# A change to a kernel

A Trainium2 kernel in raw Bass. Each change is traced through the code before it is run; then its result is given, and at the end why.

## The inputs

From the reference program:

~~~python
kernel_name = 'mk_adaln_d1_jaxref_r8_2eb056'
~~~

The reference program's inputs, by name, type and shape:

~~~text
L0_attn_x: float32 [2, 1024, 128]
L0_attn_W_dq: float32 [128, 32]
L0_attn_W_uq: float32 [32, 128]
L0_attn_W_dkv: float32 [128, 32]
L0_attn_W_uk: float32 [32, 128]
L0_attn_W_uv: float32 [32, 128]
L0_attn_W_o: float32 [128, 128]
L0_ffn_Wr1: float32 [128, 32]
L0_ffn_br1: float32 [32]
L0_ffn_Wr2: float32 [32, 8]
L0_ffn_br2: float32 [8]
L0_ffn_Ws1: float32 [128, 512]
L0_ffn_bs1: float32 [512]
L0_ffn_Ws2: float32 [512, 128]
L0_ffn_bs2: float32 [128]
L0_ffn_We1: float32 [8, 128, 512]
L0_ffn_be1: float32 [8, 512]
L0_ffn_We2: float32 [8, 512, 128]
L0_ffn_be2: float32 [8, 128]
L0_c: float32 [2, 128]
L0_wmod: float32 [128, 768]
~~~

## The kernel

This version passes the check below. Parts that the changes do not touch are left out, as marked.

~~~python
from contextlib import ExitStack
import concourse.bass as bass
from concourse import mybir
ALU = mybir.AluOpType
ACT = mybir.ActivationFunctionType
AX_X = mybir.AxisListType.X
F32 = mybir.dt.float32
BF16 = mybir.dt.bfloat16
U32 = mybir.dt.uint32
I32 = mybir.dt.int32
P = 128
LOWEST = -3.0e38
ONES2 = 1.0019378662109375
EPS = 1e-5
HQ = 4
DK = 8
VW = 32
CROSS = 72
HALF = 512
QW = HQ * HALF
NBUF = 5
def max_units():
    out = []
    for c in range(2):
        for i in range(4 * c, 4 * c + 4):
            w = P * (i - 4 * c + 1)
            n = HALF // w if w < 384 else 1
            if c:
                out += [(c, i, h, 1, 0, HALF, False, 0) for h in range(HQ)]
            out += [(c, i, h, n, HALF * c, w, True, c) for h in range(0, HQ, n)]
    return out
def score_units():
    out = []
    for c in range(2):
        for j in range(4 * c + 4):
# ... lines 36 to 38 left out
            out += [(c, j, h, n, q0, w, P * j == q0) for h in range(0, HQ, n)]
# ... lines 40 to 83 left out
def attention_order(tasks):
# ... lines 85 to 129 left out
    order += [("begin", 0, 0), ("half", 3, 0), ("half", 3, 1), ("first", 0, 0), UPS[0], UPS[1]]
    for i in range(ROUTED):
# ... lines 132 to 134 left out
        if i in LISTS:
            order += [("list", LISTS[i][0], part) for part in LISTS[i][1]]
# ... lines 137 to 144 left out
def unit_banks(units, turned_out):
    last_of, held, prior = {}, [], []
    last, chain, ring = False, 0, 0
    after = units.index(turned_out)
    lent = None
    for a, (kind, t, k) in enumerate(units):
        last = last or kind == "half"
# ... lines 152 to 170 left out
def adaln_layer(nc, x, cT, wmod, wdqT, wdkvT, wuq, wuk, wuv, wo, wr1, br1, wr2, br2,
                ws1, ws2, bs2, we1, we2, be2, b1T, out):
    B, S, C = x.shape
    assert (B, S, C) == (2, 1024, 128)
    NT = B * S // P
# ... lines 176 to 178 left out
    NQ = 16 // HQ
# ... lines 180 to 208 left out
    with ExitStack() as ctx:
# ... lines 210 to 236 left out
        after = sb("after", [P, HQ, P], BF16)
# ... lines 238 to 253 left out
        eps = sb("eps", [P, NT], F32)
        hT = sb("hT", [P, NT * P], F32)
        parts = sb("parts", [P, 2, 3, NT * P], BF16)
        valt = sb("valt", [P, NT, C], F32)
        S3 = sb("S3", [P, 3, 2, HQ * S], BF16)
        vb = sb("vb", [P, 2, 8, HQ, VW], F32)
        pr = sb("pr", [P, NBUF, HQ, HALF], F32)
        mxp = sb("mxp", [P, 2, 2, HQ, 4], F32)
        negm = sb("negm", [P, 2, HQ * 4], F32)
        negr = sb("negr", [P, 2, HQ * 4], F32)
        neg3 = sb("neg3", [P, 2, 3, HQ * 4], BF16)
        negT = sb("negT", [3 * HQ * 4, 2, P], BF16)
        osb = sb("osb", [P, 2, 512], F32)
        r1 = osb
        rden = sb("rden", [P, 2, 4, HQ], F32)
        attn = sb("attn", [P, NT, C], F32)
        xn = attn
        raw = [attn[:, 4 * k:4 * k + 4, :].rearrange("p n c -> p (n c)") for k in (2, 3)] + [
            hT[:, HALF * k:HALF * k + HALF] for k in range(2)]
        gsgn, gabs = (raw[k].rearrange("p (k b c) -> p k b c", k=2, b=B) for k in range(2))
        ones3 = pr[0:3, NBUF - 1, 0, 0:HALF // 2].bitcast(BF16)
        aT = [hT[:, 1024:1536], hT[:, 1536:2048], hT[:, 1536:2048], osb[:, 0, :]]
        sT = [[pr[:, c, f, :] for f in range(NF)] for c in range(4)]
        weights = S3[:, 0:2, :, :].rearrange("p s a n -> p (s a n)").bitcast(F32).rearrange("p (e n) -> p e n", e=NE)
        free = parts[:, :, :, :].rearrange("p a b n -> p (a b n)")
        yk = free[:, 0:4 * NT * C].bitcast(F32).rearrange("p (n k c) -> p n k c", k=2, c=C)
        late = S3[:, 2, :, :].rearrange("p a n -> p (a n)").bitcast(F32)
        acc = late[:, 0:NT * C].rearrange("p (n c) -> p n c", c=C)
        yst = late[:, 2048:2048 + ROWS * C].rearrange("p (n c) -> p n c", c=C)
        xrow = sb("xrow", [P, XR, ROWW], F32)
        xTg = sb("xTg", [P, 2, C], F32)
        yout = attn
        junk = valt[:, :, :].rearrange("p n c -> p (n c)")[:, 0:(NE + SPARE) * ROWW].rearrange("p (r c) -> p r c", c=ROWW)
        junki = junk.bitcast(I32)
        rowsk = free[:, 0:2 * 16 * ROWW].bitcast(F32).rearrange("p (g n k c) -> p g n k c", g=2, n=4, k=2)
        rowski = free[:, 0:2 * 16 * ROWW].bitcast(I32).rearrange("p (g n k c) -> p g n k c", g=2, n=4, k=2)
        wcur = vb[:, :, :, :, :].rearrange("p a j h c -> p a (j h c)")
        hid = pr[:, 4, 0:2, :]
        h2T = hT
        r1T = free[0:33, 8192:8192 + 2 * NT * P].bitcast(F32)
        rowm = free[:, 6400:6400 + 4 * B * C].bitcast(F32).rearrange("p (k b c) -> p k b c", k=2, b=B)
        lg = sb("lg", [P, NT, NE], F32)
        gt = sb("gt", [P, NT, NE], F32)
        pg = sb("pg", [P, NT, 2], F32)
        gsm = sb("gsm", [P, NT], F32)
        top = sb("top", [P, NT, 8], F32)
        topi = sb("topi", [P, NT, 8], U32)
        topf = sb("topf", [P, NT, 2], F32)
        tw = sb("tw", [P, NT, 2], F32)
        sel = sb("sel", [P, 4, 2, 4, NE], F32)
        chosen = sb("chosen", [P, 5 * NE], BF16)
        upper = sb("upper", [P, P], BF16)
        ones = sb("ones", [P, P], BF16)
        carry = sb("carry", [P, NE], F32)
        place = sb("place", [P, 4, NE], F32)
        place1 = sb("place1", [P, 2, 4, NE], F32)
        rowi = sb("rowi", [P, 4, 2, 4], I32)
        at_e = sb("at_e", [P, NE + 1], F32)
        upto = sb("upto", [P, NE, NE], F32)
        numt = sb("numt", [P, max(TILES)], F32)
        full_e = sb("full_e", [P, NE], F32)
        more_e = sb("more_e", [P, NE], F32)
        below = sb("below", [P, NE, NE], F32)
        ends_e = sb("ends_e", [P, NE], F32)
        gap_e = sb("gap_e", [P, NE], F32)
        took_e = sb("took_e", [P, NE], F32)
        past = sb("past", [P, max(TILES), NE], F32)
        pastw = sb("pastw", [P, max(TILES), NE], F32)
        tile_e = sb("tile_e", [P, max(TILES)], F32)
        tile_q = sb("tile_q", [P, max(TILES)], F32)
        tile_i = sb("tile_i", [P, ROUTED], I32)
        tile_r = sb("tile_r", [P, ROUTED], I32)
        rowz = sb("rowz", [P, NE], I32)
        idle = sb("idle", [P, 256], F32)
        bcur = sb("bcur", [P, FREE, NF], F32)
        turned = sb("turned", [P, 2], F32)
        sh_up = sb("sh_up", [P, FF], F32)
        sh_dn = sb("sh_dn", [P, NF, C], F32)
        NH = HQ * NQ
        kd = nc.dram_tensor("k_parts", [B, NQ, DK, 3, HQ + 1, S], BF16, kind="Internal").ap()
# ... lines 334 to 340 stand in the diff
            shift_ready yk_in0 yk_in1 yk_in2 yk_in3 bg_ready chosen_ready rowmod_ready h2_ready
            xt_ready xt_done up_w down_w hid_ready y_done
            const_ready pad_ready chain_v chain_p chain_a cs_ready csb_ready comp_ready wqkv_ready mod_ready mod_done r1b_ready ones_ready
            var_ready std_ready xn_ready xT_ready hT_ready qk_ready hi_ready r1_ready mid_ready lo_ready
            v_ready v_done aux_ready aux_free negm_ready neg3_ready score_ready exp_done
            vb_ready pv_done o_done var2_ready
            xn2_ready gx_ready up_ready dn_ready acc_done y_ready wog_ready
            act_free rowm_ready gs_ready""".split()
        s = {n: sem(n) for n in names}
        x_in = [s[f"x_in{k}"] for k in range(4)]
        parts_out = [s["parts_out0"], s["parts_out1"]]
        s_in = [s[f"s_in{k}"] for k in range(3)]
        rows_in = [s[f"rows_in{k}"] for k in range(XR)]
        sent = [s[f"sent{k}"] for k in range(4)]
        y_stored = [s[f"y_stored{k}"] for k in range(ROWS)]
        yk_in = [s[f"yk_in{k}"] for k in range(4)]
        block = ctx.enter_context(nc.Block())
        QK = [(b, kq, half) for b in range(B) for half in range(2) for kq in range(2)]
        done = lambda b, kq, half: QK.index((b, kq, half)) + 1
        qk_bank = [bank[2], oacc[:, 0, :], oacc[:, 1, :]]
        STATS = [slice(0, 4), slice(4, 8), slice(8, 16)]
        def freed(x):
            return (s["act_free"] if x in ON_ACT else s["aux_free"], FREED[x])
        def score_bank(g):
            return bank[(WIDE + (g - WIDE) % 4) % 3 if (g - WIDE) % 4 < 3 else 3] if g >= WIDE else bank[g % RING]
        def place_of(t):
            return (t + 1) % 3, t // NQ, t % NQ
        @block.sync
        def _(sp):
            xv = x.rearrange("b (n p) c -> p (b n) c", p=P)
            def load_x(g):
                sp.dma_start(x_sb[:, 4 * g:4 * g + 4, :], xv[:, 4 * g:4 * g + 4, :]).then_inc(x_in[g], 16)
            load_x(0)
            for dst, src in ((wd_sb[:, 0, :], wdqT), (wd_sb[:, 1, :], wdkvT), (wu_sb[:, 0, :], wuq),
                             (wu_sb[:, 1, :], wuk), (wu_sb[:, 2, :], wuv)):
                sp.dma_start(dst, src).then_inc(s["wq_in"], 16)
            for g in range(1, 4):
                load_x(g)
            sp.dma_start(wo_sb[:, :], wo).then_inc(s["wo_in"], 16)
            sp.wait_ge(s["ones_ready"], 1)
            for r3 in range(3):
                sp.dma_start(S3[CROSS:CROSS + 3, r3, 0, :].rearrange("r (m n) -> r m n", n=HALF),
                             ones3.unsqueeze(1).broadcast_to([3, HQ * S // HALF, HALF])).then_inc(s["ones_out"], 16)
            def store_first(half):
                cols = slice(HALF * half, HALF * half + HALF)
                for kq in range(2):
                    for part in range(3):
# ... lines 388 to 394 stand in the diff
                    sp.wait_ge((s["hi_ready"], s["mid_ready"], s["lo_ready"])[part], done(b, 0, 1))
                    sp.dma_start(kd[b, u0:NQ, :, part, 0:HQ, :].rearrange("u d h n -> (u d) h n"),
                                 parts[DK * HQ * u0:P, 0, part, b * S:(b + 1) * S]).then_inc(parts_out[b], 16)
                for part in range(3):
                    sp.wait_ge((s["hi_ready"], s["mid_ready"], s["lo_ready"])[part], done(b, 1, 1))
                    for c in range(2):
                        cols = slice(b * S + HALF * c, b * S + HALF * c + HALF)
                        sp.dma_start(qd[b, c, part, u0:NQ, :, :, :].rearrange("u d h n -> (u d h) n"),
                                     parts[DK * HQ * u0:P, 1, part, cols]).then_inc(parts_out[b], 16)
            def load_k(t, cols, sem):
                r3, b, u = place_of(t)
                src = kd[b, u, :, :, 0:HQ, cols].rearrange("d a h n -> (d a) h n")
                for a in range(3):
                    sp.dma_start(S3[24 * a:24 * a + 24, r3, 0, :].rearrange("r (h n) -> r h n", h=HQ)[:, :, cols],
                                 src).then_inc(sem, 16)
            def load_q(t, c, sem):
                r3, b, u = place_of(t)
                for a in range(3):
                    src = qd[b, c, a, u].rearrange("d h n -> d (h n)")
                    sp.dma_start(S3[24 * a:24 * a + 24, r3, 1, QW * c:QW * c + QW],
                                 src.unsqueeze(1).broadcast_to([DK, 3, QW])).then_inc(sem, 16)
            def load(t):
                r3, b, _ = place_of(t)
                sp.wait_ge(parts_out[b], 16 * 9)
                if t >= 3:
                    sp.wait_ge(s["score_ready"], NU * (t - 2))
                load_k(t, slice(0, S), s_in[r3])
                for c in range(2):
                    load_q(t, c, s_in[r3])
            def neg_rows(t, c):
                r3, _, _ = place_of(t)
                sp.wait_ge(*freed(("turn", t, c)))
                sp.dma_start(S3[CROSS:CROSS + 3, r3, 1, QW * c:QW * c + QW].rearrange("r (s q) -> r s q", q=P),
                             negT[:, c, :]).then_inc(s["negrow"], 16)
            for c in range(2):
# ... lines 430 to 437 stand in the diff
            neg_rows(0, 1)
            load(2)
            sp.wait_ge(x_in[3], 16)
            for dst, src in ((wr1_sb[:, :], wr1), (br1_sb[:, :], br1), (wr2_sb[0:32, :], wr2),
                             (wr2_sb[32:33, :], br2),
                             (be2_sb[:, :, :], be2.unsqueeze(0).broadcast_to([P, NE, C])),
                             (bs2_sb[:, :], bs2.broadcast_to([P, C])),
                             (b1_sb[:, :], b1T), (sh_up[:, :], ws1),
                             (sh_dn[:, :, :], ws2.rearrange("(f p) c -> p f c", p=P))):
                sp.dma_start(dst, src).then_inc(s["w2_in"], 16)
            for t in range(1, T):
                for c in range(2):
                    neg_rows(t, c)
                    if t == 2 and c == 0:
                        store_parts(1)
                if t + 2 < T:
                    load(t + 2)
            sp.wait_ge(s["score_ready"], NU * (T - 1))
            sp.dma_start(weights[:, :, 0:FF], we1.rearrange("e c f -> c e f")).then_inc(s["ew_in"], 16)
            for f in range(NF):
                sp.dma_start(weights[:, :, FF + C * f:FF + C * f + C],
                             we2.rearrange("e (f p) c -> f p e c", p=P)[f]).then_inc(s["ew_in"], 16)
            def load_rows(i):
                phase = max(p for p in range(3) if FIRST_TILE[p] <= i)
                if i == FIRST_TILE[phase]:
                    sp.wait_ge(s["list_ready"], phase + 1)
                    for g in range((0, 2, 3)[phase], phase + 2):
                        sp.wait_ge(sent[g], 16 * 8)
                    if phase == 2:
                        sp.wait_ge(s["filled"], 16 * (NE + 1))
                if i >= XR:
                    sp.wait_ge(y_stored[(i - XR) % ROWS], 16 * ((i - XR) // ROWS + 1))
                at = sp.value_load(tile_r[0:1, i:i + 1], min_val=0, max_val=P * (NE * REGION + SPARE - 1))
                sp.dma_start(xrow[:, i % XR, :], xd[bass.ds(at, P), :]).then_inc(rows_in[i % XR], 16)
            sp.wait_ge(s["blank_ready"], 1)
            sp.dma_start(xd[NE * REGION * P:, :].rearrange("(d p) c -> p d c", p=P),
                         junk[:, NE:, :]).then_inc(s["filled"], 16)
            for i in range(FIRST_TILE[2]):
                load_rows(i)
            sp.wait_ge(s["rowz_ready"], 1)
            for e in range(NE):
                at = sp.value_load(rowz[0:1, e:e + 1], min_val=0, max_val=P * (NE * REGION - 1))
                sp.dma_start(xd[bass.ds(at, P), :], junk[:, e, :]).then_inc(s["filled"], 16)
            for i in range(FIRST_TILE[2], ROUTED):
                load_rows(i)
            for j in range(ROWS):
                sp.wait_ge(y_stored[j], 16 * len(range(j, ROUTED, ROWS)))
            for g in range(4):
                sp.dma_start(yk[:, 4 * g:4 * g + 4, :, :],
                             yd[0:2 * TOK, :].rearrange("(p n k) c -> p n k c", n=NT, k=2)[:, 4 * g:4 * g + 4, :, :]
                             ).then_inc(yk_in[g], 16)
            yv = out.rearrange("b (n p) c -> p (b n) c", p=P)
            for g in range(4):
                sp.wait_ge(s["y_ready"], g + 1)
                sp.dma_start(yv[:, 4 * g:4 * g + 4, :], yout[:, 4 * g:4 * g + 4, :]).then_inc(s["y_out"], 16)
            sp.wait_ge(s["y_out"], 64)
        @block.gpsimd
        def _(pool):
            link = [0]
            def chained(ins):
                link[0] += 1
                ins.then_inc(s["chain_p"], 1)
                pool.wait_ge(s["chain_p"], link[0])
            chained(pool.memset(ident[:, :], 0.0))
            chained(pool.affine_select(out=ident[:, :], in_=ident[:, :], compare_op=ALU.not_equal, fill=1.0,
                                       base=0, pattern=[[-1, P]], channel_multiplier=1))
            pool.tensor_copy(identb[:, :], ident[:, :]).then_inc(s["const_ready"], 1)
            chained(pool.memset(after[:, :, :], 0.0))
            pool.affine_select(out=after[:, :, :], in_=after[:, :, :], compare_op=ALU.is_ge, fill=LOWEST,
                               base=0, pattern=[[0, HQ], [1, P]], channel_multiplier=-1).then_inc(s["const_ready"], 1)
            chained(pool.memset(later[:, :], 0.0))
            pool.affine_select(out=later[:, HALF - P:HALF], in_=later[:, HALF - P:HALF], compare_op=ALU.is_ge,
                               fill=LOWEST, base=0, pattern=[[-1, P]], channel_multiplier=1).then_inc(s["const_ready"], 1)
            pool.memset(mxp[:, :, :, :, :], LOWEST).then_inc(s["const_ready"], 1)
            pool.iota(iota8[:, :], pattern=[[1, NE]], base=0, channel_multiplier=0,
                      allow_small_or_imprecise_dtypes=True).then_inc(s["const_ready"], 1)
            chained(pool.memset(ones3[:, :].bitcast(F32), ONES2))
            pool.sem_inc(s["ones_ready"], 1)
            pool.wait_ge(s["const_ready"], 5)
            def low(n, r):
                b, kq, half = QK[n]
                cols = slice(b * S + 512 * half, b * S + 512 * half + 512)
                pool.wait_ge(s["mid_ready"], n + 1)
                pool.tensor_tensor(parts[:, kq, 2, cols], r, parts[:, kq, 1, cols],
                                   ALU.subtract).then_inc(s["lo_ready"], 1)
                pool.wait_ge(s["lo_ready"], n + 1)
            def residue(n):
                b, kq, half = QK[n]
                cols = slice(b * S + 512 * half, b * S + 512 * half + 512)
                pool.wait_ge(*freed(("proj", n, 0)))
                pool.wait_ge(s["hi_ready"], n + 1)
                pool.tensor_tensor(raw[n % 4], raw[n % 4], parts[:, kq, 0, cols],
# ... lines 530 to 533 left out
            chained(pool.memset(vb[:, :, :, :, DK:DK + 1], 1.0))
# ... lines 535 to 559 left out
            def values(t):
                _, b, u = place_of(t)
# ... lines 562 to 567 left out
                src = valt[:, 8 * b:8 * b + 8, HQ * DK * u:HQ * DK * u + HQ * DK]
                pool.tensor_copy(vb[:, t % 2, :, :, 0:DK],
                                 src.rearrange("p j (h d) -> p j h d", h=HQ)).then_inc(s["vb_ready"], 1)
# ... lines 571 to 584 left out
            def scaled_rows(g):
# ... lines 586 to 592 left out
                chained(pool.tensor_tensor(own[:, :, 0, 0:C], xn[:, 4 * g:4 * g + 4, :],
                                           rowm[:, 1, g // 2:g // 2 + 1, :].broadcast_to([P, 4, C]), ALU.mult))
                pool.iota(rowski[:, g % 2, :, :, C], pattern=[[2, 4], [1, 2]], base=8 * g, channel_multiplier=2 * NT)
            def second_rows(g):
                own = rowsk[:, g % 2, :, :, :]
                chained(pool.tensor_tensor(own[:, :, 1, 0:C], own[:, :, 0, 0:C],
                                           rowm[:, 0, g // 2:g // 2 + 1, :].broadcast_to([P, 4, C]), ALU.add))
            def first_rows(g):
                own = rowsk[:, g % 2, :, :, :]
                pool.tensor_tensor(own[:, :, 0, 0:C], own[:, :, 0, 0:C],
                                   rowm[:, 0, g // 2:g // 2 + 1, :].broadcast_to([P, 4, C]), ALU.add).then_inc(s["h2_ready"], 1)
# ... lines 604 to 607 left out
            def add_bias(g):
                b = g // 2
                tiles = slice(4 * g, 4 * g + 4)
                pool.tensor_tensor(x_sb[:, tiles, :], x_sb[:, tiles, :],
                                   bg[:, b:b + 1, :].broadcast_to([P, 4, C]), ALU.add).then_inc(s["x3_ready"], 1)
# ... lines 613 to 657 left out
                            scaled_rows(g)
                        elif step == NORM_AT + 11:
                            second_rows(g)
                        elif step == NORM_AT + 13:
                            first_rows(g)
                        elif step == NORM_AT + 15:
                            add_bias(g)
                    norms = [(g, step + 1) for g, step in norms if step < NORM_AT + 15]
                    for n, step in split:
                        if step == RES_AT:
                            residue(n)
                        elif step == LOW_AT:
                            low(n, raw[n % 4])
                    split = [(n, step + 1) for n, step in split if step < LOW_AT]
                    at = NU * t + k
                    if sends and sends[0][0] <= at:
                        pool.wait_ge(s["score_ready"], at)
                        send(*sends.pop(0)[1])
                elif kind == "pf" and t < 2:
                    first = max([at + SEND_LAG] + [x[0] + SEND_EVERY for x in sends])
                    sends += [(first + SEND_EVERY * m, (t, m // 2, m % 2)) for m in range(8)]
                elif kind == "pf" and t == 2:
                    sends += [(0, (t, m // 2, m % 2)) for m in range(8)]
                elif kind == "pf":
                    for m in range(8):
                        send(t, m // 2, m % 2)
                    add_bias(t)
                elif kind == "tail":
                    for _ in range(min(2, len(sends))):
                        send(*sends.pop(0)[1])
                    scatter(t)
        @block.scalar
        def _(act):
            act.dma_start(cT_sb[:, :], cT).then_inc(s["c_in"], 16)
            act.dma_start(wmod_sb[:, 0:2 * C], wmod[:, 0:2 * C]).then_inc(s["wm_in0"], 16)
            act.dma_start(wmod_sb[:, 2 * C:], wmod[:, 2 * C:]).then_inc(s["wm_in1"], 16)
            act.wait_ge(s["c_in"], 16)
            act.activation(cs[:, :], cT_sb[:, :], ACT.Silu).then_inc(s["cs_ready"], 1)
            def root(k):
                ns = STATS[k]
                act.wait_ge(s["var_ready"], k + 1)
                act.activation(std[:, ns], var[:, ns], ACT.Sqrt).then_inc(s["std_ready"], 1)
            def h_out(g):
                act.wait_ge(s["xT_ready"], g + 1)
                if g == 0:
                    act.wait_ge(s["mod_done"], 1)
                act.activation(hT[:, 512 * g:512 * g + 512], bank[g % 2], ACT.Identity,
                               bias=modT[:, 0, g // 2:g // 2 + 1],
                               scale=scl[:, 0, g // 2:g // 2 + 1]).then_inc(s["hT_ready"], 1)
            def hi(n):
                b, kq, half = QK[n]
                if n < 4:
                    act.wait_ge(s["qk_ready"], n + 1)
                else:
                    act.wait_ge(*freed(("proj", n, 0)))
                act.activation(parts[:, kq, 0, b * S + 512 * half:b * S + 512 * half + 512],
                               qk_bank[n % 3] if n < 4 else raw[n % 4], ACT.Copy).then_inc(s["hi_ready"], 1)
            def mid(n):
                b, kq, half = QK[n]
                if n < 4:
                    act.wait_ge(s["r1_ready"], n + 1)
                else:
                    act.wait_ge(s["r1b_ready"], n - 3)
                act.activation(parts[:, kq, 1, b * S + 512 * half:b * S + 512 * half + 512], r1[:, n % 2, :] if n < 4 else raw[n % 4],
                               ACT.Copy).then_inc(s["mid_ready"], 1)
            def v_out(g):
                act.wait_ge(s["v_ready"], g + 1)
                act.activation(
                    valt[:, 4 * g:4 * g + 4, :], bank[g].rearrange("p (n c) -> p n c", n=4),
                    ACT.Copy).then_inc(s["v_done"], 1)
            root(0)
            h_out(0)
            root(1)
            hi(0)
            hi(1)
            mid(0)
            mid(1)
            h_out(1)
            root(2)
            hi(2)
# ... lines 738 to 743 stand in the diff
                act.activation(xn[:, n, :], x_sb[:, n, :], ACT.Identity, bias=shift[:, n:n + 1], scale=rst[:, n:n + 1]
                               ).then_inc(s["xn_ready"], 1)
# ... lines 746 to 751 stand in the diff
                c, j, h, n, q0, w, _ = SCORE[k]
                g = NU * t + k
                group = NG * t + GROUPS.index((c, j))
                if h == 0 and group >= NBUF:
                    act.wait_ge(s["pv_done"], group - NBUF + 1)
                act.wait_ge(s["score_ready"], g + 1)
                src = score_bank(g)[:, 0:n * w].rearrange("p (h n) -> p h n", h=n)
                at = q0 - HALF * c
                act.activation(pr[:, group % NBUF, h:h + n, at:at + w], src, ACT.Exp,
                               scale=float(DK) ** -0.5).then_inc(s["exp_done"], 1)
            def o_out(t, c):
                act.wait_ge(s["pv_done"], NG * t + LAST_GROUP[c] + 1)
                if t >= 1:
                    act.wait_ge(s["aux_ready"], PLACE["out", t - 1, c] + 1)
                for cols in ([slice(0, 256), slice(256, 512)] if (t, c) == (T - 1, 1) else [slice(0, 512)]):
                    act.activation(osb[:, c, cols], oacc[:, c, cols], ACT.Copy).then_inc(s["o_done"], 1)
            def raw_out(n, a):
                act.wait_ge(s["aux_ready"], a + 1)
                act.activation(raw[n % 4], unit[a], ACT.Copy).then_inc(s["act_free"], 1)
            def value_out(g, a):
                act.wait_ge(s["aux_ready"], a + 1)
                act.activation(valt[:, 4 * g:4 * g + 4, :], unit[a].rearrange("p (n c) -> p n c", n=4),
                               ACT.Copy).then_inc(s["act_free"], 1)
            def attn_turned(g, h, a):
                n, w = span(g, h)
                act.wait_ge(s["aux_ready"], a + 1)
                act.activation(aT[g][:, P * n - 512 * g:P * (n + w) - 512 * g], unit[a][:, 0:P * w],
                               ACT.Copy).then_inc(s["act_free"], 1)
            def hidden_turned(g, h, a):
                n, w = span(g, h)
                act.wait_ge(s["aux_ready"], a + 1)
                act.wait_ge(s["lo_ready"], 8)
                act.activation(h2T[:, P * n:P * (n + w)], unit[a][:, 0:P * w], ACT.Identity,
                               bias=modT[:, 3, g // 2:g // 2 + 1],
                               scale=scl[:, 1, g // 2:g // 2 + 1]).then_inc(s["act_free"], 1)
            def router_relu(g, h, a):
                n, w = span(g, h)
                act.wait_ge(s["aux_ready"], a + 1)
                act.wait_ge(s["pad_ready"], 1)
                act.activation(r1T[0:32, P * n:P * (n + w)], unit[a][0:32, 0:P * w], ACT.Relu,
                               bias=br1_sb[:, 0:1]).then_inc(s["act_free"], 1)
            shared_bias = b1_sb[:, NF * NE:NF * NE + NF]
            def up_silu(c, f, a):
                act.wait_ge(s["aux_ready"], a + 1)
                act.activation(sT[c][f], unit[a], ACT.Silu, bias=shared_bias[:, f:f + 1]).then_inc(s["act_free"], 1)
            def x_copy(i):
                act.wait_ge(s["xt_ready"], i + 1)
                act.activation(xTg[:, i % 2, :], mx[:, 1, 0:P], ACT.Copy).then_inc(s["xt_done"], 1)
            def silu_tile(i):
                act.wait_ge(s["up_ready"], i + 1)
                if i >= 2:
                    act.wait_ge(s["dn_ready"], i - 1)
                for f in range(NF):
                    ins = act.activation(hid[:, i % 2, P * f:P * f + P], sc[:, i % 2, P * f:P * f + P], ACT.Silu,
                                         bias=bcur[:, i % FREE, f:f + 1])
                ins.then_inc(s["hid_ready"], 1)
            weighed = []
            split = []
            for kind, t, k in ORDER:
                if kind == "score":
                    exps(t, k)
                    for n, step in split:
                        if step == HI_AT:
                            hi(n)
                        elif step == MID_AT:
                            mid(n)
                    split = [(n, step + 1) for n, step in split if step < MID_AT]
                    if weighed and weighed[0][0] <= NU * t + k:
                        o_out(*weighed.pop(0)[1])
                    at = NU * t + k
                elif kind == "proj":
                    raw_out(t, PLACE[kind, t, k])
                    split.append((t, 0))
                elif kind == "val":
                    value_out(t, PLACE[kind, t, k])
                elif kind == "weigh" and k in LAST_GROUP:
                    weighed.append((at + 1, (t, LAST_GROUP.index(k))))
                elif kind == "out" and weighed and weighed[0][1] == (t, k):
                    o_out(*weighed.pop(0)[1])
                elif (kind, t, k) in ON_ACT:
# ... lines 832 to 840 left out
                elif kind == "begin":
                    o_out(*weighed.pop(0)[1])
                    x_copy(0)
                    act.wait_ge(s["w2_in"], 16 * 9)
# ... lines 845 to 865 left out
        def _(dve):
# ... lines 867 to 894 left out
            def residue(n):
                b, kq, half = QK[n]
# ... lines 897 to 899 left out
                dve.tensor_tensor(r1[:, n % 2, :], qk_bank[n % 3],
                                  parts[:, kq, 0, b * S + 512 * half:b * S + 512 * half + 512],
# ... lines 902 to 931 left out
            def mod_out(a):
# ... lines 933 to 935 left out
                for b in range(B):
                    ins = dve.tensor_copy(csB[:, b, :], cs[:, b:b + 1].broadcast_to([P, P]))
                ins.then_inc(s["csb_ready"], 1)
            def gates_out(a):
# ... lines 940 to 948 left out
                dve.wait_ge(s["wo_in"], 16)
# ... lines 950 to 952 left out
                dve.wait_ge(s["w2_in"], 16 * 9)
                dve.tensor_tensor(bg[:, :, :], gB[:, 1, :, :], bs2_sb[:, :].unsqueeze(1).broadcast_to([P, B, C]),
# ... lines 955 to 972 left out
            def second_stats(g, part):
                if part == 0 or g == 3:
                    dve.wait_ge(*freed(("wo", g, part if g == 3 else 0)))
                for n in range(4 * g + 2 * part, 4 * g + 2 * part + 2):
# ... lines 977 to 1021 left out
            def best_index(g, part):
                for n in range(4 * g + 2 * part, 4 * g + 2 * part + 2):
# ... lines 1024 to 1046 left out
            def neg_out(t, c, a):
                dve.wait_ge(s["aux_ready"], a + 1)
                if t >= 1:
                    dve.wait_ge(s["negrow"], 16 * (2 * t + c - 1))
                dve.tensor_copy(negT[:, c, :], unit[a][0:3 * HQ * 4, 0:64].bitcast(BF16)).then_inc(s["aux_free"], 1)
# ... lines 1052 to 1055 left out
            def part_out(t, c, i, w, a):
                _, b, u = place_of(t)
                dve.wait_ge(s["aux_ready"], a + 1)
                ps = unit[a][:, 0:P * w].rearrange("p (i h c) -> p i h c", i=w, h=HQ)
                chained(dve.reciprocal(rden[:, c, i:i + w, :], ps[:, :, :, DK]))
                dst = attn[:, 8 * b + 4 * c + i:8 * b + 4 * c + i + w, HQ * DK * u:HQ * DK * u + HQ * DK]
                dve.tensor_tensor(dst.rearrange("p i (h c) -> p i h c", h=HQ), ps[:, :, :, 0:DK],
                                  rden[:, c, i:i + w, :].unsqueeze(3).broadcast_to([P, w, HQ, DK]),
                                  ALU.mult).then_inc(s["aux_free"], 1)
            def choose(g):
                ns = slice(4 * g, 4 * g + 4)
                chained(dve.tensor_copy(topf[:, ns, :], topi[:, ns, 0:2]))
                chained(dve.tensor_tensor(sel[:, g], iota8[:, :].unsqueeze(1).unsqueeze(1).broadcast_to([P, 2, 4, NE]),
                                          topf[:, ns, :].rearrange("p n k -> p k n").unsqueeze(3).broadcast_to([P, 2, 4, NE]),
# ... lines 1070 to 1072 left out
            def slots_of(g, a):
# ... lines 1074 to 1077 left out
                chained(dve.tensor_tensor(place[:, :, :], pfx[:, 0:4, :], carry[:, :].unsqueeze(1).broadcast_to([P, 4, NE]),
                                          ALU.add))
                dve.tensor_tensor(carry[:, :], carry[:, :], pfx[:, 4, :], ALU.add).then_inc(s["aux_free"], 1)
                chained(dve.tensor_tensor(place1[:, :, :, :], place[:, :, :].unsqueeze(1).broadcast_to([P, 2, 4, NE]), sel[:, g],
# ... lines 1082 to 1089 left out
            def tile_list(p, part):
                n, at = TILES[p], FIRST_TILE[p]
                if part == 0:
                    half = (1 - P) / (2 * P) if p < 2 else (P - 1) / (2 * P)
                    chained(dve.tensor_scalar(full_e[:, :], carry[:, :], 1.0 / P, half, ALU.mult, ALU.add))
# ... lines 1095 to 1097 left out
                elif part == 1:
                    chained(dve.tensor_tensor(below[:, :, :], more_e[:, :].unsqueeze(1).broadcast_to([P, NE, NE]),
                                              upto[:, :, :], ALU.mult))
                    chained(dve.tensor_reduce(ends_e[:, :], below[:, :, :], AX_X, ALU.add))
                    chained(dve.tensor_tensor(past[:, 0:n, :], numt[:, 0:n].unsqueeze(2).broadcast_to([P, n, NE]),
                                              ends_e[:, :].unsqueeze(1).broadcast_to([P, n, NE]), ALU.is_ge))
                elif part == 2:
                    chained(dve.tensor_tensor(pastw[:, 0:n, :], past[:, 0:n, :],
                                              gap_e[:, :].unsqueeze(1).broadcast_to([P, n, NE]), ALU.mult))
# ... lines 1107 to 1119 left out
            def shared_out(c, a):
                gate = gB[:, 1, c // 2:c // 2 + 1, :].broadcast_to([P, 4, C])
# ... lines 1122 to 1130 left out
            def up_copy(i):
                if i == 0:
                    dve.wait_ge(s["ew_in"], 16 * (NF + 1))
# ... lines 1134 to 1145 left out
            def y_out(i):
# ... lines 1147 to 1151 left out
            def gate_sums():
                chained(dve.tensor_tensor(gt[:, :, :], lg[:, :, :], top[:, :, 0:1].broadcast_to([P, NT, NE]), ALU.subtract))
# ... lines 1154 to 1158 left out
            for kind, t, k in ORDER:
# ... lines 1160 to 1233 left out
                elif kind == "half":
# ... lines 1235 to 1251 left out
                elif kind == "tail":
                    y_out(t)
# ... lines 1254 to 1263 left out
            for g in range(4):
                tiles = slice(4 * g, 4 * g + 4)
                gate = gB[:, 1, g // 2:g // 2 + 1, :].broadcast_to([P, 4, C])
# ... lines 1267 to 1274 left out
        def _(pe):
# ... lines 1276 to 1282 left out
            pe.wait_ge(s["wm_in0"], 16)
# ... lines 1284 to 1287 left out
            pe.wait_ge(s["wq_in"], 80)
# ... lines 1289 to 1300 left out
            def project_to(dst, n):
                b, kq, half = QK[n]
                return pe.matmul(dst, wqkv[:, 1 - kq, :], hT[:, b * S + 512 * half:b * S + 512 * half + 512],
# ... lines 1304 to 1341 left out
            def mod_late(a):
                pe.wait_ge(s["wm_in1"], 16)
# ... lines 1344 to 1356 left out
            def max_scores(t, k, a):
                c, i, h0, n, k0, w, diagonal, _ = MAXU[k]
                r3, _, _ = place_of(t)
# ... lines 1360 to 1363 left out
                if t == 0 and k in (0, LAST_MAX[0] + 1):
                    pe.wait_ge(s[f"first_in{c}"], 16 * 6)
                dst = unit[a]
                for m in range(n):
                    q = QW * (i // 4) + HALF * (h0 + m) + P * (i % 4)
                    kk = S * (h0 + m) + k0
                    ins = pe.matmul(dst[:, w * m:w * m + w], S3[0:CROSS, r3, 1, q:q + P],
                                    S3[0:CROSS, r3, 0, kk:kk + w], start=(m == 0), stop=True,
                                    skip_group_check=(m > 0))
                ins.then_inc(s["aux_ready"], 1)
            def turn_max(t, c, a):
                pe.wait_ge(s["neg3_ready"], 2 * t + c + 1)
                ring_free(a)
                pe.transpose(unit[a][0:3 * HQ * 4, 0:64].bitcast(BF16),
                             neg3[:, c, :, :].rearrange("p a c -> p (a c)"), identb[:, :]).then_inc(s["aux_ready"], 1)
            def score_unit(t, k):
                c, j, h0, n, q0, w, diagonal = SCORE[k]
                r3, _, _ = place_of(t)
# ... lines 1382 to 1386 left out
                if g == 0:
                    pe.wait_ge(s["ones_out"], 48)
                    pe.wait_ge(s["hT_ready"], 4)
                    pe.wait_ge(s["r1_ready"], 4)
                if k == FIRST_SCORE[c]:
                    pe.wait_ge(s["negrow"], 16 * (2 * t + c + 1))
                dst = score_bank(g)
                for m in range(n):
                    kk = S * (h0 + m) + P * j
                    q = QW * c + HALF * (h0 + m) + q0 - HALF * c
                    ins = pe.matmul(dst[:, w * m:w * m + w], S3[0:CROSS + 3, r3, 0, kk:kk + P],
                                    S3[0:CROSS + 3, r3, 1, q:q + w], start=(m == 0), stop=True,
# ... lines 1399 to 1403 left out
            def weigh(t, k):
# ... lines 1405 to 1414 left out
                for h in range(HQ):
# ... lines 1416 to 1439 left out
            def attn_turn(g, h, a):
                n, w = span(g, h)
                pe.wait_ge(*freed(("half", 3, h) if g == 3 else ("out", NQ * (g // 2) + NQ - 1, g % 2)))
# ... lines 1443 to 1464 left out
            def route(g, h, a):
                n, w = span(g, h)
                pe.wait_ge(s["w2_in"], 16 * 9)
# ... lines 1468 to 1536 left out
            def fill(dst, n):
                for _ in range(n):
                    pe.matmul(dst, identb[:, :], parts[:, 0, 0, 0:HALF], start=True, stop=True)
            pe.wait_ge(s["mod_done"], 1)
            pe.wait_ge(s["r1_ready"], 4)
            for kind, t, k in ORDER:
# ... lines 1543 to 1567 left out
                elif kind == "half":
# ... lines 1569 to 1599 left out
def kernel(**inputs):
# ... lines 1601 to 1608 left out
    by_dim = lambda v: v.reshape(v.shape[0], -1, HQ, DK).swapaxes(2, 3).reshape(v.shape)
    data = {
        "x": a["attn_x"], "cT": a["c"].T, "wmod": a["wmod"], "wdqT": a["attn_W_dq"].T, "wdkvT": a["attn_W_dkv"].T,
        "wuq": by_dim(a["attn_W_uq"]), "wuk": by_dim(a["attn_W_uk"]), "wuv": a["attn_W_uv"], "wo": a["attn_W_o"],
        "wr1": a["ffn_Wr1"], "br1": a["ffn_br1"].reshape(-1, 1), "wr2": a["ffn_Wr2"], "br2": row(a["ffn_br2"]),
        "ws1": a["ffn_Ws1"], "ws2": a["ffn_Ws2"], "bs2": row(a["ffn_bs2"]), "we1": a["ffn_We1"], "we2": a["ffn_We2"],
        "be2": a["ffn_be2"], "b1T": biases.transpose(2, 0, 1).reshape(128, -1),
# ... lines 1616 to 1626 left out
~~~

## The check

Each version is built for the chip and then run in the instruction-level simulator with its race detector on. The run must end, and the outputs must be finite and agree with the reference within bounds. A version can fail by a data race, a semaphore race, a deadlock, NaN or inf, wrong values, a read of memory that it has not written, or a refusal by the build. The simulator fills memory that was never written with NaN and refuses most reads of bytes that still belong to an earlier tile. The race detector takes semaphore waits and drains, with what follows from them, as order. Queue order serves between TensorE's matmuls and transposes, except in the row-tile case below; on another engine it does not order a compute instruction's write after an earlier compute instruction's read, whatever the distance. It also counts as data races, when nothing orders them, two engines on one PSUM bank and 32-partition quadrant, reads included; two matmuls from different row tiles of one tiling mode into one bank and quadrant; and two Pool instructions in which different Q7 cores both read or both write the same 16 partitions, the cores being counted from each operand's start partition. A wait on an engine's compute instruction covers its earlier compute instructions. Most reads of SBUF or PSUM bytes last written under another tensor's name are refused, padding included.

## Change 1, to the kernel above

~~~diff
--- before.py
+++ after.py
@@ -334,7 +334,7 @@
         qd = nc.dram_tensor("q_parts", [B, 2, 3, NQ, DK, HQ, HALF], BF16, kind="Internal").ap()
         xd = nc.dram_tensor("slot_rows", [(NE * REGION + SPARE) * P, ROWW], F32, kind="Internal").ap()
         yd = nc.dram_tensor("token_results", [2 * TOK + (NE + SPARE) * P, C], F32, kind="Internal").ap()
-        names = """x_in0 x_in1 x_in2 x_in3 c_in wm_in0 wm_in1 wq_in wo_in w2_in k_out q_out parts_out0 parts_out1 ones_out first_in0 first_in1 s_in0 s_in1 s_in2 negrow y_out ew_in
+        names = """x_in0 x_in1 x_in2 x_in3 c_in wm_in0 wm_in1 wq_in wo_in w2_in k_out q_out q_out1 parts_out0 parts_out1 ones_out first_in0 first_in1 s_in0 s_in1 s_in2 negrow y_out ew_in
             rows_in0 rows_in1 rows_in2 rows_in3 rows_in4 rows_in5 rows_in6 rows_in7 rows_in8 rows_in9 rows_in10 rows_in11 rows_in12 rows_in13 rows_in14 rows_in15
             y_stored0 y_stored1 y_stored2 y_stored3 y_stored4 y_stored5 y_stored6 y_stored7 y_stored8 y_stored9 y_stored10 y_stored11 y_stored12 y_stored13 y_stored14 y_stored15 y0_ready
             blank_ready filled rowz_ready x3_ready sent0 sent1 sent2 sent3 rowi_ready list_ready tile_ready
@@ -388,7 +388,8 @@
                         sp.wait_ge((s["hi_ready"], s["mid_ready"], s["lo_ready"])[part], done(0, kq, half))
                         dst = qd[0, half, part, 0] if kq else kd[0, 0, :, part, 0:HQ, cols]
                         sp.dma_start(dst,
-                                     parts[0:HQ * DK, kq, part, cols]).then_inc(s[("k_out", "q_out")[kq]], 16)
+                                     parts[0:HQ * DK, kq, part, cols]
+                                     ).then_inc(s[("q_out1" if half else "q_out") if kq else "k_out"], 16)
             def store_parts(b):
                 u0 = 0 if b else 1
                 for part in range(3):
@@ -430,8 +431,6 @@
                 store_first(c)
                 sp.wait_ge(s["k_out"], 48 * c + 48)
                 load_k(0, slice(HALF * c, HALF * c + HALF), s[f"first_in{c}"])
-                sp.wait_ge(s["q_out"], 48 * c + 48)
-                load_q(0, c, s[f"first_in{c}"])
             store_parts(0)
             neg_rows(0, 0)
             load(1)
@@ -738,6 +737,13 @@
             hi(3)
             mid(2)
             mid(3)
+            def first_q(c):
+                act.wait_ge(s[("q_out", "q_out1")[c]], 48)
+                for a in range(3):
+                    src = qd[0, c, a, 0].rearrange("d h n -> d (h n)")
+                    act.dma_start(S3[24 * a:24 * a + 24, 0, 1, QW * c:QW * c + QW],
+                                  src.unsqueeze(1).broadcast_to([DK, 3, QW])).then_inc(s[f"first_in{c}"], 16)
+            first_q(0)
             v_out(0)
             v_out(1)
             def normalise(n):
@@ -746,6 +752,7 @@
             act.wait_ge(s["shift_ready"], 1)
             for n in range(8, 16):
                 normalise(n)
+            first_q(1)
             h_out(2)
             h_out(3)
             def exps(t, k):
~~~

### Trace

1. The hunks, in order.
   - `names` gains `q_out1`, one more semaphore.
   - `store_first` sends the half-1 q stores to `q_out1`. Half 0 keeps `q_out`, and k keeps `k_out`.
   - The sync loop over `c` loses the `q_out` wait and `load_q(0, c, ...)`.
   - ScalarE gains `first_q(c)`: a wait on 48, then three DMAs from `qd[0, c, a, 0]` into `S3[24a:24a+24, 0, 1, QW*c:QW*c+QW]`, incrementing `first_in{c}`. `first_q(0)` runs after `mid(3)`.
   - `first_q(1)` runs after the normalise loop and before `h_out(2)`.

2. Semaphore counts of the stores. `store_first(0)` does three q stores (part 0, 1, 2), so `q_out` reaches 48. `store_first(1)` does three, so `q_out1` reaches 48. `first_q` waits for 48 of its own semaphore, which is the full total. A partial count from the other half cannot fill it, so this wait proves all three stores landed. `k_out` still gets 48 per half, and its waits of 48 and 96 cover every store issued by then. These counts close.

3. Counts on `first_in{c}`. `load_k` adds 3 x 16 from sync and `first_q` adds 3 x 16 from ScalarE, 96 in total. PE waits with `pe.wait_ge(s[f"first_in{c}"], 16 * 6)`, i.e. 96. Two queues feed one semaphore, but the wait asks for the whole total, so no early completion can stand in for a missing one.

4. Can ScalarE block for ever at `first_q(0)`? It needs `store_first(0)`, which waits for `done(0, 1, 0)`. `QK` runs (0,0,0), (0,1,0), (0,0,1), (0,1,1), so that is 2: `hi(1)`, `mid(1)` and two `low` steps. ScalarE has issued `hi` and `mid` 0 to 3 before `first_q(0)`, and Pool's `low` waits for `mid_ready`. For `first_q(1)` the value is 4, fed by `hi(3)`, `mid(3)`, `low(3)`. Between the two halves sync waits only for `k_out` 48, from its own stores. Pool's exact early order is left out, but no printed line makes it depend on `v_out`, `normalise` or `h_out(2)`. The printed lines show no cycle.

5. Legality of the new DMAs. Issue from ScalarE is HWDGE; the source and destination are both BF16, so there is no cast. Partitions come from dim 0, `24a:24a+24`, and the source view is `[DK, 3, QW]` = 8 x 3 x 2048 against 24 x 2048. The removed `load_q` used the same source broadcast, and the destination names each element once. Nothing is refused here.

6. Does the destination match the one removed? Old code: `r3, b, u = place_of(t)` and `S3[24 * a:24 * a + 24, r3, 1, QW * c:QW * c + QW]`. `place_of(t)` returns `(t + 1) % 3, t // NQ, t % NQ`, with `NQ = 16 // HQ` = 4. For t = 0 it gives r3 = 1, b = 0, u = 0. The source indices `qd[0, c, a, 0]` agree with b = 0, u = 0. The destination slot in `first_q` is written as a literal `0`, while the old value was 1. For a = 0, c = 0 the write goes to partitions 0:24, slot 0, side 1, columns 0:2048; for a = 2, c = 1 to partitions 48:72, slot 0, side 1, columns 2048:4096. All six go to slot 0.

7. Who reads q for unit 0? `max_scores` takes `r3, _, _ = place_of(t)`, again 1 at t = 0, and uses `S3[0:CROSS, r3, 1, q:q + P]` as the stationary operand. With k = 0, `MAXU[0]` is (0, 0, 0, 1, 0, 512, False, 0). So q = 0, and the read is `S3[0:72, 1, 1, 0:128]`, with the moving side `S3[0:72, 1, 0, 0:512]`. The moving side was written by `load_k(0, ...)`, which uses `place_of` and so slot 1. The q side needs another writer.

8. Could another DMA fill slot 1 side 1 before that read?
   - The ones rows go to partitions 72:75, side 0 only.
   - `neg_rows(0, c)` writes partitions 72:75 of slot 1 side 1, and only after the turn that follows these very matmuls.
   - `load(1)` has r3 = 2, `load(2)` r3 = 0.
   - `load(3)` has r3 = 1, but waits for `score_ready` at `NU * 1`, after unit 0 has been scored.
   - `weights` covers slots 0 and 1 but is loaded after `NU * (T - 1)` scores. `late`, `acc` and `yst` are slot 2.

   No printed line writes partitions 0:72 of slot 1 side 1 before unit 0. The 96 of `first_in0` is reached all the same, so the wait passes and guards the wrong bytes.

9. Do the stray writes race with `load(2)`, which does own slot 0? For c = 0 and 1, `neg_rows(0, 1)` stands ahead of `load(2)` on sync and waits for the freed turn of (0, 1). That turn needs `neg3_ready`, which depends on the maxima of both `first_in0` and `first_in1` work. The stray DMAs have landed by then, and `load(2)` overwrites them in order. Thus slot 0 is merely written twice, and no race precedes the fault.

10. The remaining move: dropping `load_q` from sync leaves `store_parts(0)` starting earlier. It waits on `hi_ready`, `mid_ready` and `lo_ready` itself, and its u range starts at 1 (`u0 = 0 if b else 1`), disjoint from unit 0 in `qd`. That closes.

11. Weighing. The slot error occurs on every schedule: PE's first maximum matmul of unit 0 loads 72 partitions of `S3[.., 1, 1, ..]` that nothing has written. The memory holds the simulator's NaN fill; had the read been let through, the NaN would run through scores and softmax, so NaN is the second reading of the same fault. The forecast is a read of never-written memory at the first `max_scores(0, 0, a)`.

Verdict before the run: it reads memory that it has not written, or goes out of bounds (chance of passing: 2 in 100).

### Result

The version read memory that it had not written, or went out of bounds.

~~~text
RuntimeError: Attempt to read data for sbuf tensor S3 (id: 44) accessed memory that's uninitialized
~~~

## Trying a fix

Steps 6 and 7 found this fault. The uninitialized bytes of `S3` are partitions 0:72 of slot 1, side 1, because `first_q` writes slot 0 while `place_of(0)` gives 1. The repair must supply slot 1 as its destination; both halves share the one literal.

~~~diff
--- before.py
+++ after.py
@@ -742,5 +742,5 @@
                 for a in range(3):
                     src = qd[0, c, a, 0].rearrange("d h n -> d (h n)")
-                    act.dma_start(S3[24 * a:24 * a + 24, 0, 1, QW * c:QW * c + QW],
+                    act.dma_start(S3[24 * a:24 * a + 24, place_of(0)[0], 1, QW * c:QW * c + QW],
                                   src.unsqueeze(1).broadcast_to([DK, 3, QW])).then_inc(s[f"first_in{c}"], 16)
             first_q(0)
~~~

With slot 1 as destination, `max_scores` at t = 0 reads what `first_q` wrote, and the 96 on `first_in0` and `first_in1` covers both sides of the operands. `load(3)` reuses slot 1 only after unit 0 is scored, so its writes stay ordered. Left over is the risk the first fault hid: ScalarE waiting at `first_q(1)` while Pool or VectorE, in left-out lines, needs `h_out(2)` or later, or an order once supplied by the removed sync wait on `q_out`. Chance of passing: 85 in 100.

The patched version passed the check.

The pass confirms that slot 1 was the missing destination, and that the forecast's feared stall at `first_q(1)` does not occur in the simulator; the patched version was not run on a chip. The patch cures the fault, adds no wait and gives up no part of the change. The printed code shows no other place to mend. The cause states the unwritten partitions as fact; the message names only `S3`, so they come from the code.

## Why change 1 failed

The deciding rule comes from the check: most reads of memory that nothing has written are refused, this matmul's among them. A semaphore count proves that DMAs landed, not where they landed. Before the change, `load_q(0, c, ...)` took its slot from `place_of`, as the readers do, and that protected these lines.

A chip would be harmed too (not run): by the code, unit 0's scores would use whatever those SBUF bytes held instead of q.

The trace in hindsight. The verdict before the run was right. Step 6 decided it by computing `place_of(0)` against the literal, and step 8 found no other writer in the printed lines.

Step 7 is false in one part. "`MAXU[0]` is (0, 0, 0, 1, 0, 512, False, 0)": `max_units` adds such tuples only under `if c`, so its first is (0, 0, 0, 4, 0, 128, True, 0). The moving side "`S3[0:72, 1, 0, 0:512]`" is therefore false as well: for m = 0 it is columns 0:128. The q read of 0:128 stands.

Step 4 rests on Pool's left-out early order, and step 9 on left-out lines between `neg3_ready` and the maxima. The patched version keeps the new waits and the split semaphore, and its pass settles step 4's deadlock doubt in the simulator. Step 9's stray slot-0 writes are absent from it, so its run does not test that step.

To carry over. When a DMA moves to another engine and its helper call is written out by hand, evaluate the helper's index function and compare each destination index with the one the reader computes; a completion count that still adds up says nothing about which slot was filled.
